# A change to a kernel

A Trainium2 kernel in Tile for eight cores. Each change is traced through the code before it is run; then its result is given, and at the end why.

## The inputs

From the reference program:

~~~python
kernel_name = 'mk_metaformer_d1_conv_nchw128_3f357b'
~~~

The reference program's inputs, by name, type and shape, before any split over the cores:

~~~text
x: bfloat16 [64, 128, 28, 28]
L0_conv_th_w: bfloat16 [32, 128]
L0_conv_th_s: bfloat16 [32]
L0_conv_th_b: bfloat16 [32]
L0_conv_ph_w: bfloat16 [32, 128]
L0_conv_ph_s: bfloat16 [32]
L0_conv_ph_b: bfloat16 [32]
L0_conv_ggs_w: bfloat16 [196, 1568]
L0_conv_ggs_s: bfloat16 [196]
L0_conv_ggs_b: bfloat16 [196]
L0_conv_gxs_w: bfloat16 [32, 128]
L0_conv_gxs_s: bfloat16 [32]
L0_conv_gxs_b: bfloat16 [32]
L0_conv_ws1_w: bfloat16 [49, 197]
L0_conv_ws1_s: bfloat16 [49]
L0_conv_ws1_b: bfloat16 [49]
L0_conv_ws2_w: bfloat16 [1, 49]
L0_conv_ws2_s: bfloat16 [1]
L0_conv_ws2_b: bfloat16 [1]
L0_conv_thc_w: bfloat16 [196, 784]
L0_conv_thc_s: bfloat16 [196]
L0_conv_thc_b: bfloat16 [196]
L0_conv_phc_w: bfloat16 [196, 784]
L0_conv_phc_s: bfloat16 [196]
L0_conv_phc_b: bfloat16 [196]
L0_conv_ggc_w: bfloat16 [32, 256]
L0_conv_ggc_s: bfloat16 [32]
L0_conv_ggc_b: bfloat16 [32]
L0_conv_gxc_w: bfloat16 [196, 784]
L0_conv_gxc_s: bfloat16 [196]
L0_conv_gxc_b: bfloat16 [196]
L0_conv_wc1_w: bfloat16 [8, 33]
L0_conv_wc1_s: bfloat16 [8]
L0_conv_wc1_b: bfloat16 [8]
L0_conv_wc2_w: bfloat16 [1, 8]
L0_conv_wc2_s: bfloat16 [1]
L0_conv_wc2_b: bfloat16 [1]
L0_ffn_router_w: bfloat16 [128, 8]
L0_ffn_router_b: bfloat16 [8]
L0_ffn_expert_w: bfloat16 [8, 128, 128]
L0_ffn_expert_b: bfloat16 [8, 128]
~~~

## The kernel

This version passes the check below.

~~~python
import numpy as np
import concourse.bass as bass
import concourse.tile as tile
from concourse import mybir
from concourse.libnrt import PhysicalAddress, get_dma_mask_from_physical, logical_to_physical_core_id
BF = mybir.dt.bfloat16
F32 = mybir.dt.float32
AF = mybir.ActivationFunctionType
ALU = mybir.AluOpType
AX = mybir.AxisListType
C = 128
S = 784
CH = 112
NJ = 7
HF = 392
NB = 8
GB = 4
NE = 8
MESH = ("core_a", "core_b", "hbm")
def input_shard_spec():
    return {"x": (MESH, None, None, None)}
def kernel(tc, ins, outs):
    nc = tc.nc
    from contextlib import ExitStack
    es = ExitStack()
    with es:
        _body(es, tc, nc, ins, outs[0])
class Clock:
    def __init__(self):
        self.free = {k: 0.0 for k in "TVAGS"}
        self.ready, self.seen = {}, {}
        self.last = 0.0
    def cost(self, eng, name, out, ins):
        n = 1
        for d in out.shape[1:]:
            n *= d
        if name == "dma_start":
            return (0.5 if eng == "G" else 0.4), 2.0
        if eng == "T":
            k = min(ins[0].shape[0], 128) if ins else 128
            share = 0.25 if k <= 32 or out.shape[0] <= 32 else 0.5 if out.shape[0] <= 64 and k > 64 else 1.0
            return max(0.06, n * 0.0006 * share), 0.25
        if eng == "A":
            return 0.13 + n * 0.00083, 0.2
        if eng == "G":
            return (0.2 + n * 0.00055, 0.2) if name == "partition_broadcast" else (0.1 + n * 0.002, 0.2)
        per = 0.00104
        if all(a.dtype == BF for a in [out, *ins]) and name == "tensor_tensor":
            per = 0.00054
        return 0.07 + n * per, 0.13
    def note(self, eng, name, args, kw):
        aps = [a for a in [*args, *kw.values()] if hasattr(a, "tensor") and hasattr(a, "shape")]
        if not aps:
            return
        out = kw.get("out", aps[0])
        ins = [a for a in aps if a is not out]
        t = self.free[eng]
        for a in aps:
            if name != "dma_start" or a is not out:
                t = max(t, self.ready.get(a.tensor.name, 0.0))
            if eng != "T" and name != "dma_start":
                t = max(t, self.seen.get(a.tensor.name, 0.0))
        dur, lat = self.cost(eng, name, out, ins)
        self.free[eng] = t + dur
        self.ready[out.tensor.name] = t + (0.0 if eng == "T" and name == "matmul" else dur + lat)
        if eng == "T":
            self.seen[out.tensor.name] = t + dur + lat
        else:
            self.seen.pop(out.tensor.name, None)
        self.last = max(self.last, t + dur + (0.0 if eng == "T" else lat))
class Engine:
    def __init__(self, eng, tag, clock):
        self._eng, self._tag, self._clock = eng, tag, clock
    def __getattr__(self, name):
        fn = getattr(self._eng, name)
        if not callable(fn):
            return fn
        def call(*args, **kw):
            res = fn(*args, **kw)
            self._clock.note(self._tag, name, args, kw)
            return res
        return call
class Plan:
    TIE = 0.4
    def __init__(self, clock):
        self.clock, self.todo, self.live, self.done = clock, {}, {}, {}
    def add(self, name, gen, after=(), on="T", rank=0, at=0.0):
        self.todo[name] = (gen, list(after), on, rank, at)
    def run(self, until=None):
        while True:
            for name, (gen, after, on, rank, at) in list(self.todo.items()):
                if all(k in self.done for k in after):
                    t = max([self.done[k] for k in after], default=at)
                    self.live[name] = [t, on, rank, gen() if callable(gen) else gen]
                    del self.todo[name]
            if until is not None and all(k in self.done for k in until):
                return
            if not self.live:
                return
            start = {k: max(v[0], self.clock.free[v[1]]) for k, v in self.live.items()}
            first = min(start.values())
            name = min((k for k in start if start[k] <= first + self.TIE), key=lambda k: (self.live[k][2], start[k]))
            cur = self.live[name]
            self.clock.last = 0.0
            try:
                next(cur[3])
                cur[0] = max(cur[0], self.clock.last)
            except StopIteration:
                self.done[name] = max(cur[0], self.clock.last)
                del self.live[name]
def _body(es, tc, nc, ins, out):
    W = {}
    for k, v in ins.items():
        W[k.replace("L0_conv_", "").replace("L0_ffn_", "")] = v
    def pool(name, bufs):
        return es.enter_context(tc.tile_pool(name=name, bufs=bufs))
    const = pool("const", 1)
    xp = pool("xp", 1)
    dram = es.enter_context(tc.tile_pool(name="dram", bufs=1, space=bass.MemoryType.DRAM))
    psum = es.enter_context(tc.tile_pool(name="psum", bufs=8, space=bass.MemoryType.PSUM))
    def ps32(shape):
        return psum.tile(shape, F32, tag="ps", name="ps")
    def ps16(shape):
        return psum.tile(shape, BF, tag="ps", name="psb")
    clock = Clock()
    V, A, G, T, SY = (
        Engine(e, k, clock) for e, k in ((nc.vector, "V"), (nc.scalar, "A"), (nc.gpsimd, "G"), (nc.tensor, "T"), (nc.sync, "S"))
    )
    ET = mybir.EngineType
    order = tc.manual_schedule(engines={ET.PE, ET.DVE, ET.Activation, ET.Pool})
    order.__enter__()
    smp = pool("smp", 2)
    xsp = pool("xsp", 1)
    xcp = pool("xcp", 8)
    tpp = pool("tpp", 2)
    ttp = pool("ttp", 2)
    ptp = pool("ptp", 1)
    yp = pool("yp", 4)
    hp = pool("hp", 2)
    x1p = pool("x1p", 2)
    sbp = pool("sbp", 1)
    raw_cm = tc.tile_pool(name="raw", bufs=1)
    raw = raw_cm.__enter__()
    idf = const.tile([C, C], F32, name="idf")
    G.memset(idf[:], 0.0)
    G.affine_select(out=idf[:], in_=idf[:], compare_op=ALU.not_equal, fill=1.0, base=0, pattern=[[-1, C]], channel_multiplier=1)
    vra = const.tile([12, 196], BF, name="vra")
    vrb = const.tile([8, 392], BF, name="vrb")
    V.memset(vra[:], 0.0)
    V.memset(vrb[:], 0.0)
    idb = const.tile([C, C], BF, name="idb")
    V.tensor_copy(idb[:], idf[:])
    cent = const.tile([C, C], BF, name="cent")
    V.tensor_scalar(cent[:], idf[:], 1.0 / C, None, ALU.subtract)
    mcol = const.tile([C, 1], BF, name="mcol")
    V.memset(mcol[:], 1.0 / C)
    centf = const.tile([C, C], F32, name="centf")
    V.tensor_scalar(centf[:], idf[:], 1.0 / C, None, ALU.subtract)
    I32 = mybir.dt.int32
    def rsqrt(dst, v, shape):
        h = smp.tile(shape, I32, name="rsq_h")
        w = smp.tile(shape, F32, name="rsq_w")
        V.tensor_scalar(h[:], v.bitcast(I32), 1, None, ALU.logical_shift_right)
        V.tensor_scalar(h[:], h[:], -1.0, float(0x5F1FFFF9), ALU.mult, ALU.add)
        y = h[:].bitcast(F32)
        for it, (k, c) in enumerate(((-0.703952253, 1.6819139087), (-0.5, 1.5))):
            V.tensor_tensor(w[:], y, y, ALU.mult)
            V.scalar_tensor_tensor(w[:], w[:], k, v, ALU.mult, ALU.mult)
            V.scalar_tensor_tensor(dst if it else y, w[:], c, y, ALU.add, ALU.mult)
    x_d = W["x"][:].rearrange("b c h w -> b c (h w)")
    xt = []
    for b in range(NB):
        xt.append(xp.tile([C, S], BF, name=f"x{b}"))
    for b in range(GB):
        (A if b % 2 else SY).dma_start(out=xt[b][:], in_=x_d[b])
    thw = raw.tile([96, C], BF, name="thw")
    A.dma_start(out=thw[0:32, :], in_=W["th_w"][:])
    A.dma_start(out=thw[32:64, :], in_=W["ph_w"][:])
    A.dma_start(out=thw[64:96, :], in_=W["gxs_w"][:])
    def row(eng, t, i, lo, name, slo=0, n=None):
        v = W[name][:]
        n = n or v.shape[0] - slo
        eng.dma_start(out=t[i : i + 1, lo : lo + n], in_=v[slo : slo + n].unsqueeze(0))
    ggw_a = raw.tile([100, 2 * S], BF, name="ggw_a")
    ggw_b = raw.tile([96, 2 * S], BF, name="ggw_b")
    ws1 = raw.tile([49, 197], BF, name="ws1")
    SY.dma_start(out=ggw_a[:], in_=W["ggs_w"][0:100, :])
    SY.dma_start(out=ggw_b[:], in_=W["ggs_w"][100:196, :])
    SY.dma_start(out=ws1[:], in_=W["ws1_w"][:])
    def rowk(eng, i, name, k, st):
        v = W[name][:]
        n = v.shape[0]
        eng.dma_start(
            out=vra[i : i + 1, 0 : k * st].rearrange("o (a q) -> o a q", a=k)[:, :, 0:n],
            in_=v.unsqueeze(0).unsqueeze(0).to_broadcast([1, k, n]),
        )
    for i, nm in enumerate(("th", "ph", "gxs")):
        rowk(G, 2 * i, nm + "_s", 4, 32)
        rowk(G, 2 * i + 1, nm + "_b", 4, 32)
    gsb = const.tile([C, 196], BF, name="gsb")
    G.dma_start(out=gsb[:], in_=W["ggs_s"][:].partition_broadcast(C))
    row(G, vra, 7, 0, "ggs_b")
    rowk(G, 8, "ws1_s", 2, 64)
    rowk(G, 9, "ws1_b", 2, 64)
    for q in range(2):
        G.dma_start(out=vra[10 + q : 11 + q, 64 * q : 64 * q + 49], in_=W["ws2_w"][:])
    sig4 = const.tile([C, 4], BF, name="sig4")
    for b in range(GB, NB):
        SY.dma_start(out=xt[b][:], in_=x_d[b])
    for i, nm in enumerate(("ws2_s", "ws2_b", "wc2_s", "wc2_b")):
        SY.dma_start(out=sig4[:, i : i + 1], in_=W[nm][:].partition_broadcast(C))
    wtn = raw.tile([C, 5, S], BF, name="wtn")
    SY.dma_start(out=wtn[:, 0, :], in_=W["thc_w"][0:128, :])
    SY.dma_start(out=wtn[:, 1, :], in_=W["phc_w"][0:128, :])
    SY.dma_start(out=wtn[0:68, 2, :], in_=W["thc_w"][128:196, :])
    SY.dma_start(out=wtn[68:128, 2, :], in_=W["gxc_w"][0:60, :])
    SY.dma_start(out=wtn[0:68, 3, :], in_=W["phc_w"][128:196, :])
    SY.dma_start(out=wtn[68:128, 3, :], in_=W["gxc_w"][60:120, :])
    SY.dma_start(out=wtn[0:76, 4, :], in_=W["gxc_w"][120:196, :])
    for k, sfx in ((0, "_s"), (1, "_b")):
        row(SY, vrb, k, 0, "thc" + sfx)
        row(SY, vrb, k, 196, "gxc" + sfx, 0, 60)
        row(SY, vrb, 2 + k, 0, "phc" + sfx)
        row(SY, vrb, 2 + k, 196, "gxc" + sfx, 60)
        row(SY, vrb, 4 + k, 0, "ggc" + sfx)
        row(SY, vrb, 4 + k, 128, "wc1" + sfx)
    SY.dma_start(out=vrb[6:7, 0:8], in_=W["wc2_w"][:])
    ggcw = raw.tile([32, 256], BF, name="ggcw")
    SY.dma_start(out=ggcw[:], in_=W["ggc_w"][:])
    wc1 = raw.tile([8, 33], BF, name="wc1")
    SY.dma_start(out=wc1[:], in_=W["wc1_w"][:])
    ew = raw.tile([C, NE, C], BF, name="ew")
    SY.dma_start(out=ew[:], in_=W["expert_w"][:].rearrange("e d c -> d e c"))
    rw = const.tile([C, NE], BF, name="rw")
    SY.dma_start(out=rw[:], in_=W["router_w"][:])
    rb = const.tile([CH, NE], BF, name="rb")
    SY.dma_start(out=rb[:], in_=W["router_b"][:].partition_broadcast(CH))
    bj = const.tile([CH, NJ, C], BF, name="bj")
    G.memset(bj[:], 0.0)
    gtp = const.tile([CH, 2, NJ, C], BF, name="gtp")
    G.memset(gtp[:], 0.0)
    for j in range(NJ):
        SY.dma_start(out=bj[56 + j : 112 : 7, j, :], in_=W["expert_b"][:])
    def transpose_to(dst, src, p, f, eng="v"):
        t = ps16([f, p])
        T.transpose(t[:], src, idb[0:p, 0:p])
        (V.tensor_copy if eng == "v" else A.copy)(dst, t[:])
    thT = const.tile([C, 96], BF, name="thT")
    va_c = const.tile([C, 12], F32, name="va_c")
    va_g = const.tile([96, 12], F32, name="va_g")
    vb_c = const.tile([C, 3, 8], F32, name="vb_c")
    late = {}
    def setup_mid():
        ggT = const.tile([CH, 2, NJ, 196], BF, name="ggT")
        late["ggT"] = ggT
        transpose_to(thT[:], thw[:], 96, C)
        for hf in range(2):
            for blk, (src, n, o0) in enumerate(((ggw_a, 100, 0), (ggw_b, 96, 100))):
                t = ps16([CH, NJ, 128])
                for j in range(NJ):
                    T.transpose(t[:, j, 0:n], src[:, hf * S + j * CH : hf * S + (j + 1) * CH], idb[0:n, 0:n])
                A.copy(ggT[:, hf, :, o0 : o0 + n], t[:, :, 0:n])
                yield 0.5
        t = ps16([C, 12])
        T.transpose(t[:], vra[:, 0:128], idb[0:12, 0:12])
        V.tensor_copy(va_c[:], t[:])
        t = ps16([96, 12])
        T.transpose(t[:], vra[:, 100:196], idb[0:12, 0:12])
        V.tensor_copy(va_g[:], t[:])
        w1a = const.tile([100, 64], BF, name="w1a")
        w1b = const.tile([96, 64], BF, name="w1b")
        w1g = const.tile([C, GB, 64], BF, name="w1g")
        G.memset(w1a[:], 0.0)
        G.memset(w1b[:], 0.0)
        G.memset(w1g[:], 0.0)
        transpose_to(w1a[:, 0:49], ws1[:, 1:101], 49, 100)
        transpose_to(w1b[:, 0:49], ws1[:, 101:197], 49, 96)
        wrep = const.tile([49, C], BF, name="wrep")
        V.tensor_copy(wrep[:], ws1[:, 0:1].to_broadcast([49, C]))
        t = ps32([C, 49])
        T.matmul(t[:], lhsT=wrep[:], rhs=idb[0:49, 0:49], start=True, stop=True)
        for b in range(GB):
            V.tensor_scalar(w1g[32 * b : 32 * b + 32, b, 0:49], t[32 * b : 32 * b + 32, :], 1.0 / 32, None, ALU.mult)
        sig_c = const.tile([C, 4], F32, name="sig_c")
        V.tensor_scalar(sig_c[:], sig4[:], 0.5, None, ALU.mult)
        ws2k = const.tile([C, 2], BF, name="ws2k")
        V.tensor_copy(ws2k[:], va_c[:, 10:12])
        wc2k = const.tile([8, 1], BF, name="wc2k")
        late.update(w1a=w1a, w1b=w1b, w1g=w1g, sig_c=sig_c, ws2k=ws2k, wc2k=wc2k)
        yield 0.2
    def setup_late():
        tpx = const.tile([CH, NJ, 5, 128], BF, name="tpx")
        late["tpx"] = tpx
        for blk in range(5):
            n = 76 if blk == 4 else 128
            t = ps16([CH, NJ, 128])
            for j in range(NJ):
                T.transpose(t[:, j, 0:n], wtn[0:n, blk, j * CH : (j + 1) * CH], idb[0:n, 0:n])
            (A.copy if blk % 2 else V.tensor_copy)(tpx[:, :, blk, 0:n], t[:, :, 0:n])
            yield 0.5
        t = ps16([C, 3, 8])
        for k in range(3):
            n = 128 if k < 2 else 76
            T.transpose(t[0:n, k, :], vrb[:, 128 * k : 128 * k + n], idb[0:8, 0:8])
            V.tensor_copy(vb_c[0:n, k, :], t[0:n, k, :])
        V.tensor_copy(late["wc2k"][:], vb_c[0:8, 0, 6:7])
        gcT = const.tile([C, 2, 32], BF, name="gcT")
        late["gcT"] = gcT
        for hf in range(2):
            transpose_to(gcT[:, hf, :], ggcw[:, hf * 128 : (hf + 1) * 128], 32, 128)
        c1T = const.tile([32, 8], BF, name="c1T")
        late["c1T"] = c1T
        transpose_to(c1T[:], wc1[:, 1:33], 8, 32)
        crep = const.tile([8, C], BF, name="crep")
        V.tensor_copy(crep[:], wc1[:, 0:1].to_broadcast([8, C]))
        t = ps32([C, 8])
        T.matmul(t[:], lhsT=crep[:], rhs=idb[0:8, 0:8], start=True, stop=True)
        c1m = const.tile([C, 8], BF, name="c1m")
        V.tensor_scalar(c1m[:], t[:], 1.0 / 196, None, ALU.mult)
        c1g = const.tile([C, 8], BF, name="c1g")
        idx = const.tile([C, 8], F32, name="idx")
        G.memset(idx[:], 1.0)
        G.affine_select(out=idx[:], in_=idx[:], compare_op=ALU.is_ge, fill=0.0, base=-68, pattern=[[0, 8]], channel_multiplier=1)
        V.tensor_tensor(c1g[:], c1m[:], idx[:], ALU.mult)
        late["c1m"], late["c1g"] = c1m, c1g
        ec = const.tile([C, NE, C], BF, name="ec")
        late["ec"] = ec
        for hf in range(2):
            t = ps32([C, 512])
            T.matmul(t[:], lhsT=cent[:], rhs=ew[:].rearrange("d e c -> d (e c)")[:, hf * 512 : (hf + 1) * 512], start=True, stop=True)
            A.copy(ec[:].rearrange("d e c -> d (e c)")[:, hf * 512 : (hf + 1) * 512], t[:])
        t = ps32([C, 8])
        T.matmul(t[:], lhsT=cent[:], rhs=rw[:], start=True, stop=True)
        wcf = const.tile([C, 8], F32, name="wcf")
        V.tensor_copy(wcf[:], t[:])
        late["wcf"] = wcf
        for g in range(2):
            rm = const.tile([C, GB, 35], BF, name=f"rm{g}")
            wcb = wcf[:].unsqueeze(1).to_broadcast([C, GB, 8])
            V.tensor_copy(rm[:, :, 3:11], wcb)
            V.tensor_tensor(rm[:, :, 19:27], wcb, rm[:, :, 3:11], ALU.subtract)
            late[f"rm{g}"] = rm
        rbf = const.tile([CH, 8], F32, name="rbf")
        V.tensor_copy(rbf[:], rb[:])
        late["rbf"] = rbf
        yield 0.6
    stt, xsq, x2 = {}, {}, {}
    rst, x1t, sigt, xcs, at = {}, {}, {}, {}, {}
    def squares(g, eng):
        for i in range(GB):
            b = g * GB + i
            xsq[b] = xsp.tile([C, S], BF, name=f"xsq{b}")
            if eng is A:
                A.activation(xsq[b][:], xt[b][:], AF.Square)
            else:
                eng.tensor_tensor(xsq[b][:], xt[b][:], xt[b][:], ALU.mult)
            yield 0.2
    def a_stats(g):
        st = smp.tile([CH, GB, NJ, 2], F32, name="st")
        rs = smp.tile([CH, GB, NJ], F32, name="rs")
        stt[g], rst[g] = st, rs
        sp = ps32([CH, GB, NJ, 2])
        for i in range(GB):
            b = g * GB + i
            for k, src in enumerate((xt[b], xsq[b])):
                for j in range(NJ):
                    T.matmul(sp[:, i, j, k : k + 1], lhsT=src[:, j * CH : (j + 1) * CH], rhs=mcol[:], start=True, stop=True)
                yield 0.5
        V.tensor_copy(st[:], sp[:])
        va = smp.tile([CH, GB * NJ], F32, name="va")
        st2 = st[:].rearrange("p b j k -> p (b j) k")
        V.tensor_tensor(va[:], st2[:, :, 0], st2[:, :, 0], ALU.mult)
        V.tensor_tensor(va[:], st2[:, :, 1], va[:], ALU.subtract)
        V.tensor_scalar(va[:], va[:], 0.0, 1e-6, ALU.max, ALU.add)
        yield 0.3
        rsqrt(rs[:].rearrange("p b j -> p (b j)"), va[:], [CH, GB * NJ])
        yield 1.0
    def a_ln(g):
        rs = rst[g]
        xcs[g] = []
        x1 = x1p.tile([CH, NJ, GB, C], BF, name="x1")
        x1t[g] = x1
        def norm(i):
            b = g * GB + i
            for lo, hi in ((0, 4), (4, 7)):
                tp = ps32([CH, hi - lo, C])
                for j in range(lo, hi):
                    T.matmul(tp[:, j - lo, :], lhsT=xt[b][:, j * CH : (j + 1) * CH], rhs=cent[:], start=True, stop=True)
                V.tensor_tensor(x1[:, lo:hi, i, :], tp[:], rs[:, i, lo:hi].unsqueeze(2).to_broadcast([CH, hi - lo, C]), ALU.mult)
        def back(i):
            cp = ps16([C, S])
            for j in range(NJ):
                T.transpose(cp[:, j * CH : (j + 1) * CH], x1[:, j, i, :], idb[0:CH, 0:CH])
            c_ = xcp.tile([C, S], BF, name="xc")
            A.copy(c_[:], cp[:])
            xcs[g].append(c_)
        norm(0)
        yield 0.6
        for i in range(1, GB):
            norm(i)
            yield 0.6
            back(i - 1)
            yield 0.5
        back(GB - 1)
        yield 0.5
    def a_gate(g):
        ggT, w1a, w1b, w1g, sig_c, ws2k = (late[k] for k in ("ggT", "w1a", "w1b", "w1g", "sig_c", "ws2k"))
        xc = xcs[g]
        pr, tt = [], []
        def toks(p):
            tp = ps16([CH, NJ, C])
            for j in range(NJ):
                T.transpose(tp[:, j, :], pr[p][:, j * CH : (j + 1) * CH], idb[:])
            s_ = ttp.tile([CH, NJ, C], BF, name=f"tt{p}")
            V.tensor_copy(s_[:], tp[:])
            tt.append(s_)
        for p in range(3):
            t_ = tpp.tile([C, S], BF, name=f"proj{p}")
            for hf in range(2):
                pp = ps32([C, HF])
                for i in range(GB):
                    T.matmul(pp[32 * i : 32 * i + 32, :], lhsT=thT[:, 32 * p : 32 * p + 32], rhs=xc[i][:, hf * HF : (hf + 1) * HF], start=True, stop=True)
                A.activation(t_[:, hf * HF : (hf + 1) * HF], pp[:], AF.Relu, bias=va_c[:, 2 * p + 1 : 2 * p + 2], scale=va_c[:, 2 * p : 2 * p + 1])
                yield 0.4
            pr.append(t_)
            if p:
                toks(p - 1)
                yield 0.5
        pp = ps32([C, 2, 196])
        for k in range(2):
            for j in range(NJ):
                T.matmul(pp[:, k, :], lhsT=tt[1 - k][:, j, :], rhs=ggT[:, k, j, :], start=(j == 0), stop=(j == NJ - 1))
            yield 0.7
        pt = ptp.tile([C, 2, 196], BF, name="pt")
        V.tensor_tensor(pt[:], pp[:], gsb[:].unsqueeze(1).to_broadcast([C, 2, 196]), ALU.mult)
        yield 0.3
        ya = [yp.tile([100, S], BF, name="ya") for _ in range(GB)]
        yb = [yp.tile([96, S], BF, name="yb") for _ in range(GB)]
        hh = [hp.tile([C, S], BF, name="h") for _ in range(2)]
        def half(hf, pair):
            sl = slice(hf * HF, (hf + 1) * HF)
            pp = ps32([C, HF])
            for k in range(3):
                for q in range(2):
                    i = 2 * pair + q
                    lhs, rhs = ((w1a[:], ya[i][:, sl]), (w1b[:], yb[i][:, sl]), (w1g[:, i, :], pr[2][:, sl]))[k]
                    T.matmul(pp[64 * q : 64 * q + 64, :], lhsT=lhs, rhs=rhs, start=(k == 0), stop=(k == 2))
            A.activation(hh[pair][:, sl], pp[:], AF.Relu, bias=va_c[:, 9:10], scale=va_c[:, 8:9])
        for hf in range(2):
            sl = slice(hf * HF, (hf + 1) * HF)
            for blk, (n, o0) in enumerate(((100, 0), (96, 100))):
                gps = [ps32([n, HF]) for _ in range(GB)]
                for k in range(2):
                    for i in range(GB):
                        T.matmul(gps[i][:], lhsT=pt[32 * i : 32 * i + 32, k, o0 : o0 + n], rhs=pr[k][32 * i : 32 * i + 32, sl], start=(k == 0), stop=(k == 1))
                for i in range(GB):
                    dst = (ya, yb)[blk][i]
                    bias = (va_c, va_g)[blk][0:n, 7:8]
                    if i % 2:
                        A.activation(dst[:, sl], gps[i][:], AF.Relu, bias=bias)
                    else:
                        V.tensor_scalar(dst[:, sl], gps[i][:], bias, 0.0, ALU.add, ALU.max)
                yield 1.1
                if hf and not blk:
                    for pair in range(2):
                        half(0, pair)
                        yield 0.6
        for pair in range(2):
            half(1, pair)
            yield 0.6
        sp = ps32([CH, 2, NJ, 2])
        for pair in range(2):
            for j in range(NJ):
                T.matmul(sp[:, pair, j, :], lhsT=hh[pair][:, j * CH : (j + 1) * CH], rhs=ws2k[:], start=True, stop=True)
            yield 0.5
        sg = smp.tile([CH, GB, NJ], F32, name="sg")
        sigt[g] = sg
        A.activation(sg[:].rearrange("p (a q) j -> p a j q", q=2), sp[:], AF.Tanh, bias=sig_c[0:CH, 1:2], scale=sig_c[0:CH, 0:1])
        V.tensor_scalar(sg[:], sg[:], 0.5, 0.5, ALU.mult, ALU.add)
        yield 0.3
        av = smp.tile([CH, GB, NJ], F32, name="av")
        at[g] = av
        x1 = x1t[g]
        for lo, hi in ((0, 4), (4, 7)):
            for i in range(GB):
                V.tensor_tensor(x1[:, lo:hi, i, :], x1[:, lo:hi, i, :], sg[:, i, lo:hi].unsqueeze(2).to_broadcast([CH, hi - lo, C]), ALU.mult)
                yield 0.5
        V.tensor_tensor(av[:], rst[g][:], sg[:], ALU.mult)
    gates, ctx = {}, {}
    def b_gate(g):
        tpx, gcT, c1T, c1m, c1g, sig_c = (late[k] for k in ("tpx", "gcT", "c1T", "c1m", "c1g", "sig_c"))
        x1 = x1t[g]
        vcb = lambda blk, k, n: vb_c[0:n, blk // 2, 2 * (blk % 2 if blk < 4 else 1) + k : 2 * (blk % 2 if blk < 4 else 1) + k + 1]
        sb = []
        for blk in range(5):
            n = 76 if blk == 4 else 128
            pp = ps32([n, GB * C])
            for j in range(NJ):
                T.matmul(pp[:], lhsT=tpx[:, j, blk, 0:n], rhs=x1[:, j].rearrange("p b c -> p (b c)"), start=(j == 0), stop=(j == NJ - 1))
                if j % 2:
                    yield 0.5
            s_ = sbp.tile([n, GB, C], BF, name=f"sb{blk}")
            A.activation(s_[:].rearrange("p b c -> p (b c)"), pp[:], AF.Relu, bias=vcb(blk, 1, n), scale=vcb(blk, 0, n))
            sb.append(s_)
            yield 0.4
        t1, p1, t2, p2, x3 = sb
        gc = []
        for k in range(2):
            (l1, l2), (r1, r2) = ((t1, t2), (p1, p2)) if k == 0 else ((p1, p2), (t1, t2))
            pp = ps32([C, GB, C])
            for i in range(GB):
                T.matmul(pp[:, i, :], lhsT=l1[:, i, :], rhs=r1[:, i, :], start=True, stop=False)
                T.matmul(pp[:, i, :], lhsT=l2[0:68, i, :], rhs=r2[0:68, i, :], start=False, stop=True)
            s_ = sbp.tile([C, GB * C], BF, name=f"gc{k}")
            (A.copy if k == 0 else V.tensor_copy)(s_[:], pp[:].rearrange("p b c -> p (b c)"))
            gc.append(s_)
            yield 0.6
        cps = []
        def tr(i):
            cp = ps16([C, S])
            for j in range(NJ):
                T.transpose(cp[:, j * CH : (j + 1) * CH], x1[:, j, i, :], idb[0:CH, 0:CH])
            cps.append(cp)
        fl = "p b c -> p (b c)"
        pw = ps32([8, GB * C])
        T.matmul(pw[:], lhsT=c1g[:], rhs=t2[:].rearrange(fl), start=True, stop=False)
        T.matmul(pw[:], lhsT=c1g[:], rhs=p2[:].rearrange(fl), start=False, stop=False)
        T.matmul(pw[:], lhsT=c1m[0:76, :], rhs=x3[:].rearrange(fl), start=False, stop=False)
        yield 0.8
        pp = ps32([32, GB * C])
        T.matmul(pp[:], lhsT=gcT[:, 0, :], rhs=gc[1][:], start=True, stop=False)
        T.matmul(pp[:], lhsT=gcT[:, 1, :], rhs=gc[0][:], start=False, stop=True)
        gj = sbp.tile([32, GB * C], BF, name="gj")
        A.activation(gj[:], pp[:], AF.Relu, bias=vb_c[0:32, 0, 5:6], scale=vb_c[0:32, 0, 4:5])
        yield 0.6
        tr(0)
        yield 0.4
        T.matmul(pw[:], lhsT=c1T[:], rhs=gj[:], start=False, stop=True)
        h2 = sbp.tile([8, GB * C], BF, name="h2")
        A.activation(h2[:], pw[:], AF.Relu, bias=vb_c[0:8, 1, 5:6], scale=vb_c[0:8, 1, 4:5])
        yield 0.4
        tr(1)
        yield 0.6
        pp = ps32([C, GB])
        for i in range(GB):
            T.matmul(pp[:, i : i + 1], lhsT=h2[:, i * C : (i + 1) * C], rhs=late["wc2k"][:], start=True, stop=True)
        gg = smp.tile([C, GB], F32, name="gg")
        A.activation(gg[:], pp[:], AF.Tanh, bias=sig_c[:, 3:4], scale=sig_c[:, 2:3])
        V.tensor_scalar(gg[:], gg[:], 0.5, 0.5, ALU.mult, ALU.add)
        yield 0.3
        rm = late[f"rm{g}"]
        rq = smp.tile([C, GB, 2], BF, name="rq")
        fr = smp.tile([C, GB, 10], F32, name="fr")
        V.tensor_tensor(fr[:, :, 2:10], late["wcf"][:].unsqueeze(1).to_broadcast([C, GB, 8]), gg[:].unsqueeze(2).to_broadcast([C, GB, 8]), ALU.mult)
        V.tensor_scalar(fr[:, :, 0], gg[:], 1.0 / C, None, ALU.mult)
        V.scalar_tensor_tensor(fr[:, :, 1], gg[:], 1.0 / C, gg[:], ALU.mult, ALU.mult)
        A.activation(rq[:, :, 0], fr[:, :, 0], AF.Copy, scale=2.0)
        A.activation(rm[:, :, 1], fr[:, :, 0], AF.Copy, scale=2.0)
        A.copy(rq[:, :, 1], fr[:, :, 1])
        cen = ps32([C, GB, 10])
        T.matmul(cen[:], lhsT=centf[:], rhs=fr[:], start=True, stop=True)
        yield 0.8
        V.tensor_copy(rm[:, :, 11:19], cen[:, :, 2:10])
        V.tensor_tensor(rm[:, :, 2], cen[:, :, 1], fr[:, :, 1], ALU.add)
        V.tensor_tensor(rm[:, :, 27:35], cen[:, :, 2:10], rm[:, :, 11:19], ALU.subtract)
        A.copy(rm[:, :, 0], cen[:, :, 0])
        q = smp.tile([CH, GB, NJ, 21], F32, name="q")
        yield
        for i in range(GB):
            b = g * GB + i
            qp = ps32([CH, NJ, 37])
            for j in range(NJ):
                sl = slice(j * CH, (j + 1) * CH)
                T.matmul(qp[:, j, 2:37], lhsT=xt[b][:, sl], rhs=rm[:, i, :], start=True, stop=True)
                T.matmul(qp[:, j, 0:2], lhsT=xsq[b][:, sl], rhs=rq[:, i, :], start=True, stop=True)
            A.copy(q[:, i], qp[:, :, 0:21])
            V.tensor_tensor(q[:, i, :, 5:21], q[:, i, :, 5:21], qp[:, :, 21:37], ALU.add)
            yield 1.1
        ctx[g] = (gg, q, cps, tr)
    def mix(g, i):
        b = g * GB + i
        gg, q, cps, tr = ctx[g]
        x2[b] = x2p.tile([C, S], BF, name="x2")
        V.scalar_tensor_tensor(x2[b][:], cps[i][:], gg[:, i : i + 1], xt[b][:], ALU.mult, ALU.add)
    def route(g):
        q = ctx[g][1]
        H = GB // 2
        a = at[g]
        m, ex2 = stt[g][:, :, :, 0], stt[g][:, :, :, 1]
        sh = [CH, GB, NJ]
        hs = range(2)
        bs = [slice(h * H, (h + 1) * H) for h in hs]
        sh8 = [CH, H, NJ, 8]
        def sm(name, s=sh):
            return smp.tile(s, F32, name=name)
        two = lambda name, s: [smp.tile(s, F32, name=name) for _ in hs]
        L, k1, l2 = two("L", sh8), two("k1", sh8), two("l2", sh8)
        mq, t1, mean2, e2 = sm("mq", [CH, GB, NJ, 2]), sm("t1"), sm("mean2"), sm("e2")
        b8 = lambda ap: ap.unsqueeze(3).to_broadcast(sh8)
        V.tensor_tensor(mq[:], q[:, :, :, 3:5], m.unsqueeze(3).to_broadcast([CH, GB, NJ, 2]), ALU.mult)
        V.tensor_tensor(t1[:], a[:], q[:, :, :, 2], ALU.mult)
        V.tensor_tensor(mq[:], q[:, :, :, 0:2], mq[:], ALU.subtract)
        V.tensor_tensor(mean2[:], t1[:], m, ALU.add)
        V.tensor_tensor(e2[:], a[:], mq[:, :, :, 1], ALU.mult)
        V.tensor_tensor(mean2[:], mean2[:], mean2[:], ALU.mult)
        V.tensor_tensor(e2[:], e2[:], mq[:, :, :, 0], ALU.add)
        V.tensor_tensor(mean2[:], ex2, mean2[:], ALU.subtract)
        V.tensor_tensor(e2[:], e2[:], a[:], ALU.mult)
        V.tensor_tensor(L[0][:], q[:, bs[0], :, 13:21], b8(a[:, bs[0]]), ALU.mult)
        V.tensor_tensor(e2[:], e2[:], mean2[:], ALU.add)
        V.tensor_tensor(L[1][:], q[:, bs[1], :, 13:21], b8(a[:, bs[1]]), ALU.mult)
        V.tensor_scalar(e2[:], e2[:], 0.0, 1e-5, ALU.max, ALU.add)
        yield
        for h in hs:
            V.tensor_tensor(L[h][:], L[h][:], q[:, bs[h], :, 5:13], ALU.add)
        r2 = sm("r2")
        rsqrt(r2[:].rearrange("p b j -> p (b j)"), e2[:].rearrange("p b j -> p (b j)"), [CH, GB * NJ])
        yield
        f8 = lambda t_: t_[:].rearrange("p b j e -> p (b j) e")
        f1 = lambda t_: t_[:].rearrange("p b j -> p (b j)")
        for h in hs:
            V.tensor_tensor(L[h][:], L[h][:], b8(r2[:, bs[h]]), ALU.mult)
        for h in hs:
            V.tensor_tensor(f8(L[h]), f8(L[h]), late["rbf"][:].unsqueeze(1).to_broadcast([CH, H * NJ, 8]), ALU.add)
        mx1, mx2, th = (two(nm, [CH, H, NJ]) for nm in ("mx1", "mx2", "th"))
        for h in hs:
            V.tensor_reduce(f1(mx1[h]), f8(L[h]), AX.X, ALU.max)
        yield
        for h in hs:
            V.tensor_tensor(k1[h][:], L[h][:], b8(mx1[h][:]), ALU.is_equal)
        for h in hs:
            V.scalar_tensor_tensor(l2[h][:], k1[h][:], -1e30, L[h][:], ALU.mult, ALU.add)
        yield
        for h in hs:
            V.tensor_reduce(f1(mx2[h]), f8(l2[h]), AX.X, ALU.max)
        for h in hs:
            V.tensor_tensor(mx1[h][:], mx2[h][:], mx1[h][:], ALU.subtract)
            A.activation(th[h][:], mx1[h][:], AF.Tanh, scale=0.5)
        yield
        for h in hs:
            V.tensor_tensor(L[h][:], L[h][:], b8(mx2[h][:]), ALU.is_ge)
        for h in hs:
            V.scalar_tensor_tensor(k1[h][:], k1[h][:], -2.0, L[h][:], ALU.mult, ALU.add)
        yield
        for h in hs:
            V.scalar_tensor_tensor(k1[h][:], k1[h][:], 0.5, b8(th[h][:]), ALU.mult, ALU.mult)
        for h in hs:
            V.scalar_tensor_tensor(l2[h][:], L[h][:], 0.5, k1[h][:], ALU.mult, ALU.add)
        for h in hs:
            gt = smp.tile([CH, H, 2, NE, NJ], BF, name="gt")
            gv = gt[:].rearrange("p b k e j -> p b k j e")
            A.copy(gv[:, :, 1], l2[h][:])
            V.tensor_tensor(gv[:, :, 0], l2[h][:], b8(r2[:, bs[h]]), ALU.mult)
            if g and not h:
                dst = gtp[:].rearrange("p s j (q r) -> p j s q r", r=32)[:, :, :, :, 0]
                V.tensor_tensor(
                    dst, l2[h][:, 0].rearrange("p j (s q) -> p j s q", s=2), r2[:, 0].unsqueeze(2).unsqueeze(3).to_broadcast([CH, NJ, 2, 4]), ALU.mult
                )
            for i in range(H):
                gates[g * GB + h * H + i] = gt[:, i]
        yield
    def mixes(g):
        tr = ctx[g][3]
        for i in range(GB):
            if i >= 2:
                tr(i)
            mix(g, i)
            yield
    def warm():
        w = smp.tile([C, 4], BF, name="warm")
        G.partition_broadcast(w[:], idb[0:1, 0:4])
        yield
    gTs, gbs = {}, {}
    def f_front(b):
        tp = ps16([CH, CH])
        T.transpose(tp[:], gates[b].rearrange("p k e j -> p (k e j)"), idb[0:CH, 0:CH])
        gT = smp.tile([CH, CH], BF, name="gT", bufs=4)
        A.copy(gT[:], tp[:])
        gTs[b] = gT
        if b == GB:
            for s_ in range(2):
                tq = ps16([C, S])
                for j in range(NJ):
                    T.transpose(tq[:, j * CH : (j + 1) * CH], gtp[:, s_, j, :], idb[0:CH, 0:CH])
                A.copy(gq[:, s_, :], tq[:])
        else:
            gr = gr4[32 * (b % 4) : 32 * (b % 4) + 1, :]
            G.dma_start(out=gr.rearrange("o (p t) -> o p t", t=CH), in_=gT[0:56, :])
        yield
    def f_spread(b):
        gb = gbp.tile([C, NE, S], BF, name="gb")
        if b == GB:
            for q in range(4):
                G.partition_broadcast(gb[:, 2 * q : 2 * q + 2].rearrange("p e s -> p (e s)"), gq[32 * q : 32 * q + 1].rearrange("o s t -> o (s t)"))
        else:
            G.partition_broadcast(gb[:].rearrange("p e s -> p (e s)"), gr4[32 * (b % 4) : 32 * (b % 4) + 1, :])
        gbs[b] = gb
        yield
    def f_mul(b):
        gb = gbs[b]
        for lo in range(0, NE, 2):
            V.tensor_tensor(gb[:, lo : lo + 2], gb[:, lo : lo + 2], x2[b][:].unsqueeze(1).to_broadcast([C, 2, S]), ALU.mult)
            yield
    def f_back(b):
        gb, gT = gbs[b], gTs[b]
        slot = (lambda e: e // 2 + 4 * (e % 2)) if b == GB else (lambda e: e)
        ec = late["ec"]
        ot = op.tile([C, S], BF, name="ot")
        pps = [ps32([C, HF]) for _ in range(2)]
        sls = [slice(hf * HF, (hf + 1) * HF) for hf in range(2)]
        for hf in range(2):
            T.matmul(pps[hf][:], lhsT=idb[:], rhs=x2[b][:, sls[hf]], start=True, stop=False)
            for j in range(NJ):
                lo, hi = max(j * CH, hf * HF), min((j + 1) * CH, (hf + 1) * HF)
                if lo < hi:
                    T.matmul(pps[hf][:, lo - hf * HF : hi - hf * HF], lhsT=bj[:, j, :], rhs=gT[:, lo - j * CH : hi - j * CH], start=False, stop=False)
            yield
        for e0 in (0, 4):
            for hf in range(2):
                for e in range(e0, e0 + 4):
                    T.matmul(pps[hf][:], lhsT=ec[:, slot(e), :], rhs=gb[:, e, sls[hf]], start=False, stop=(e == NE - 1))
                if e0:
                    A.copy(ot[:, sls[hf]], pps[hf][:])
                yield
        exchange(b, ot)
        yield
    def chain(*gens):
        for g_ in gens:
            yield from g_
    out_v = out[:].rearrange("(r i) c h w -> i r c (h w)", r=8)
    def peers(arm):
        lg = arm.logical
        first = lg - lg % 8
        phys = [logical_to_physical_core_id(first + r, arm.node_id_4, trn_type="TRN2") for r in range(8)]
        masks = [get_dma_mask_from_physical(p, phys[0]) for p in phys]
        return lg % 8, PhysicalAddress.from_phys(phys[0]), masks
    def exchange(b, ot):
        rv = rvs[b]
        for arm in tc.SwitchCoreId([mybir.EngineType.Pool, mybir.EngineType.SP], n=256):
            r, to, masks = peers(arm)
            if r == 0:
                cc.wait_entry_barrier(synchronizes=[rv[:]])
                nc.sync.dma_start(out=out_v[b, 0], in_=ot[:])
                cc.wait_inc(cc.sems[b], sum(bin(m).count("1") for m in masks[1:]), acquire=[rv[:]], expected_ns=3000)
                for lo, hi in ((1, 3), (3, 5), (5, 7), (7, 8)):
                    nc.sync.dma_start(out=out_v[b, lo:hi], in_=rv[lo:hi])
            else:
                cc.remote_dma(rv[r], ot[:], remote_sem=cc.sems[b], pid=to.pnc, routing_id=to.rid, dma_engine_mask=masks[r])
    rvs = [dram.tile([8, C, S], BF, name=f"rv{b}") for b in range(NB)]
    plan = Plan(clock)
    plan.add("st0", chain(squares(0, V), a_stats(0), a_ln(0)), rank=1)
    plan.add("mid", setup_mid(), rank=2, at=6.0)
    plan.add("sq1", squares(1, A), on="A", at=5.0)
    plan.add("ga0", lambda: a_gate(0), after=["st0", "mid"], rank=3)
    plan.add("late", setup_late(), after=["mid"], rank=4)
    plan.add("st1", lambda: chain(a_stats(1), a_ln(1)), after=["st0", "sq1"], rank=6)
    plan.run(until=["mid", "late"])
    raw_cm.__exit__(None, None, None)
    def pool2(name, bufs):
        return es.enter_context(tc.tile_pool(name=name, bufs=bufs, reuse_waits="tile"))
    gbp = pool2("gbp", 3)
    gr4 = gbp.tile([C, NE * S], BF, name="gr4", bufs=1)
    gq = gbp.tile([C, 2, S], BF, name="gq", bufs=1)
    x2p = pool2("x2p", 8)
    op = pool2("op", 3)
    with tc.collective(replica_groups=[list(range(8))], shared_outs=[rv[:] for rv in rvs], sems=NB) as cc:
        plan.add("wm", warm(), on="G")
        plan.add("ga1", lambda: a_gate(1), after=["st1", "ga0"], rank=7)
        for g in range(2):
            plan.add(f"b{g}", lambda g=g: b_gate(g), after=[f"ga{g}"] + (["b0"] if g else []), rank=(5, 8)[g])
            plan.add(f"m{g}", lambda g=g: mixes(g), after=[f"b{g}"], on="V", rank=(13, 14)[g])
            plan.add(f"r{g}", lambda g=g: route(g), after=[f"b{g}"], on="V", rank=5)
            for i in range(GB):
                b = g * GB + i
                ago = lambda k, n: [f"{k}{b - n}"] if b >= n else []
                plan.add(f"fr{b}", lambda b=b: f_front(b), after=[f"r{g}"] + ago("sp", 4) + ago("fr", 1), rank=6)
                plan.add(f"sp{b}", lambda b=b: f_spread(b), after=[f"fr{b | 1}"] + ago("sp", 1) + ago("bk", 3), on="G", rank=12)
                plan.add(f"mu{b}", lambda b=b: f_mul(b), after=[f"sp{b}", f"m{g}"] + ago("mu", 1), on="V", rank=15)
                plan.add(f"bk{b}", lambda b=b: f_back(b), after=[f"mu{b}"] + ago("bk", 1), rank=16)
        plan.run()
        order.__exit__(None, None, None)
~~~

## The check

Each version is built for the chip and then run in the instruction-level simulator with its race detector on. The run must end, and the outputs must be finite and agree with the reference within bounds. A version can fail by a data race, a semaphore race, a deadlock, NaN or inf, wrong values, a read of memory that it has not written, or a refusal by the build. The simulator fills memory that was never written with NaN and refuses most reads of bytes that still belong to an earlier tile. Tile gives a tile its slot at its first write; tiles of one tag take their slots in the order in which the code first writes them, while other ready work may be reordered; a deadlock over slots is found when the kernel is built.

## Change 1, to the kernel above

~~~diff
--- before.py
+++ after.py
@@ -15,6 +15,7 @@
 HF = 392
 NB = 8
 GB = 4
+UB = 2
 NE = 8
 MESH = ("core_a", "core_b", "hbm")
 def input_shard_spec():
@@ -138,7 +139,7 @@
     yp = pool("yp", 4)
     hp = pool("hp", 2)
     x1p = pool("x1p", 2)
-    sbp = pool("sbp", 1)
+    sbp = pool("sbp", 2)
     raw_cm = tc.tile_pool(name="raw", bufs=1)
     raw = raw_cm.__enter__()
     idf = const.tile([C, C], F32, name="idf")
@@ -158,8 +159,8 @@
     V.tensor_scalar(centf[:], idf[:], 1.0 / C, None, ALU.subtract)
     I32 = mybir.dt.int32
     def rsqrt(dst, v, shape):
-        h = smp.tile(shape, I32, name="rsq_h")
-        w = smp.tile(shape, F32, name="rsq_w")
+        h = smp.tile(shape, I32, name=f"rsq_h{shape[1]}")
+        w = smp.tile(shape, F32, name=f"rsq_w{shape[1]}")
         V.tensor_scalar(h[:], v.bitcast(I32), 1, None, ALU.logical_shift_right)
         V.tensor_scalar(h[:], h[:], -1.0, float(0x5F1FFFF9), ALU.mult, ALU.add)
         y = h[:].bitcast(F32)
@@ -487,19 +488,21 @@
                 yield 0.5
         V.tensor_tensor(av[:], rst[g][:], sg[:], ALU.mult)
     gates, ctx = {}, {}
-    def b_gate(g):
+    def b_gate(u):
         tpx, gcT, c1T, c1m, c1g, sig_c = (late[k] for k in ("tpx", "gcT", "c1T", "c1m", "c1g", "sig_c"))
-        x1 = x1t[g]
+        g, i0 = u // 2, UB * (u % 2)
+        us = slice(i0, i0 + UB)
+        x1 = x1t[g][:, :, us]
         vcb = lambda blk, k, n: vb_c[0:n, blk // 2, 2 * (blk % 2 if blk < 4 else 1) + k : 2 * (blk % 2 if blk < 4 else 1) + k + 1]
         sb = []
         for blk in range(5):
             n = 76 if blk == 4 else 128
-            pp = ps32([n, GB * C])
+            pp = ps32([n, UB * C])
             for j in range(NJ):
                 T.matmul(pp[:], lhsT=tpx[:, j, blk, 0:n], rhs=x1[:, j].rearrange("p b c -> p (b c)"), start=(j == 0), stop=(j == NJ - 1))
                 if j % 2:
                     yield 0.5
-            s_ = sbp.tile([n, GB, C], BF, name=f"sb{blk}")
+            s_ = sbp.tile([n, UB, C], BF, name=f"sb{blk}")
             A.activation(s_[:].rearrange("p b c -> p (b c)"), pp[:], AF.Relu, bias=vcb(blk, 1, n), scale=vcb(blk, 0, n))
             sb.append(s_)
             yield 0.4
@@ -507,67 +510,57 @@
         gc = []
         for k in range(2):
             (l1, l2), (r1, r2) = ((t1, t2), (p1, p2)) if k == 0 else ((p1, p2), (t1, t2))
-            pp = ps32([C, GB, C])
-            for i in range(GB):
+            pp = ps32([C, UB, C])
+            for i in range(UB):
                 T.matmul(pp[:, i, :], lhsT=l1[:, i, :], rhs=r1[:, i, :], start=True, stop=False)
                 T.matmul(pp[:, i, :], lhsT=l2[0:68, i, :], rhs=r2[0:68, i, :], start=False, stop=True)
-            s_ = sbp.tile([C, GB * C], BF, name=f"gc{k}")
+            s_ = sbp.tile([C, UB * C], BF, name=f"gc{k}")
             (A.copy if k == 0 else V.tensor_copy)(s_[:], pp[:].rearrange("p b c -> p (b c)"))
             gc.append(s_)
             yield 0.6
-        cps = []
-        def tr(i):
-            cp = ps16([C, S])
-            for j in range(NJ):
-                T.transpose(cp[:, j * CH : (j + 1) * CH], x1[:, j, i, :], idb[0:CH, 0:CH])
-            cps.append(cp)
         fl = "p b c -> p (b c)"
-        pw = ps32([8, GB * C])
+        pw = ps32([8, UB * C])
         T.matmul(pw[:], lhsT=c1g[:], rhs=t2[:].rearrange(fl), start=True, stop=False)
         T.matmul(pw[:], lhsT=c1g[:], rhs=p2[:].rearrange(fl), start=False, stop=False)
         T.matmul(pw[:], lhsT=c1m[0:76, :], rhs=x3[:].rearrange(fl), start=False, stop=False)
         yield 0.8
-        pp = ps32([32, GB * C])
+        pp = ps32([32, UB * C])
         T.matmul(pp[:], lhsT=gcT[:, 0, :], rhs=gc[1][:], start=True, stop=False)
         T.matmul(pp[:], lhsT=gcT[:, 1, :], rhs=gc[0][:], start=False, stop=True)
-        gj = sbp.tile([32, GB * C], BF, name="gj")
+        gj = sbp.tile([32, UB * C], BF, name="gj")
         A.activation(gj[:], pp[:], AF.Relu, bias=vb_c[0:32, 0, 5:6], scale=vb_c[0:32, 0, 4:5])
         yield 0.6
-        tr(0)
-        yield 0.4
         T.matmul(pw[:], lhsT=c1T[:], rhs=gj[:], start=False, stop=True)
-        h2 = sbp.tile([8, GB * C], BF, name="h2")
+        h2 = sbp.tile([8, UB * C], BF, name="h2")
         A.activation(h2[:], pw[:], AF.Relu, bias=vb_c[0:8, 1, 5:6], scale=vb_c[0:8, 1, 4:5])
         yield 0.4
-        tr(1)
-        yield 0.6
-        pp = ps32([C, GB])
-        for i in range(GB):
+        pp = ps32([C, UB])
+        for i in range(UB):
             T.matmul(pp[:, i : i + 1], lhsT=h2[:, i * C : (i + 1) * C], rhs=late["wc2k"][:], start=True, stop=True)
-        gg = smp.tile([C, GB], F32, name="gg")
+        gg = smp.tile([C, UB], F32, name="gg")
         A.activation(gg[:], pp[:], AF.Tanh, bias=sig_c[:, 3:4], scale=sig_c[:, 2:3])
         V.tensor_scalar(gg[:], gg[:], 0.5, 0.5, ALU.mult, ALU.add)
         yield 0.3
-        rm = late[f"rm{g}"]
-        rq = smp.tile([C, GB, 2], BF, name="rq")
-        fr = smp.tile([C, GB, 10], F32, name="fr")
-        V.tensor_tensor(fr[:, :, 2:10], late["wcf"][:].unsqueeze(1).to_broadcast([C, GB, 8]), gg[:].unsqueeze(2).to_broadcast([C, GB, 8]), ALU.mult)
+        rm = late[f"rm{g}"][:, us]
+        rq = smp.tile([C, UB, 2], BF, name="rq")
+        fr = smp.tile([C, UB, 10], F32, name="fr")
+        V.tensor_tensor(fr[:, :, 2:10], late["wcf"][:].unsqueeze(1).to_broadcast([C, UB, 8]), gg[:].unsqueeze(2).to_broadcast([C, UB, 8]), ALU.mult)
         V.tensor_scalar(fr[:, :, 0], gg[:], 1.0 / C, None, ALU.mult)
         V.scalar_tensor_tensor(fr[:, :, 1], gg[:], 1.0 / C, gg[:], ALU.mult, ALU.mult)
         A.activation(rq[:, :, 0], fr[:, :, 0], AF.Copy, scale=2.0)
         A.activation(rm[:, :, 1], fr[:, :, 0], AF.Copy, scale=2.0)
         A.copy(rq[:, :, 1], fr[:, :, 1])
-        cen = ps32([C, GB, 10])
+        cen = ps32([C, UB, 10])
         T.matmul(cen[:], lhsT=centf[:], rhs=fr[:], start=True, stop=True)
         yield 0.8
         V.tensor_copy(rm[:, :, 11:19], cen[:, :, 2:10])
         V.tensor_tensor(rm[:, :, 2], cen[:, :, 1], fr[:, :, 1], ALU.add)
         V.tensor_tensor(rm[:, :, 27:35], cen[:, :, 2:10], rm[:, :, 11:19], ALU.subtract)
         A.copy(rm[:, :, 0], cen[:, :, 0])
-        q = smp.tile([CH, GB, NJ, 21], F32, name="q")
-        yield
-        for i in range(GB):
-            b = g * GB + i
+        q = smp.tile([CH, UB, NJ, 21], F32, name="q")
+        yield
+        for i in range(UB):
+            b = UB * u + i
             qp = ps32([CH, NJ, 37])
             for j in range(NJ):
                 sl = slice(j * CH, (j + 1) * CH)
@@ -576,18 +569,15 @@
             A.copy(q[:, i], qp[:, :, 0:21])
             V.tensor_tensor(q[:, i, :, 5:21], q[:, i, :, 5:21], qp[:, :, 21:37], ALU.add)
             yield 1.1
-        ctx[g] = (gg, q, cps, tr)
-    def mix(g, i):
-        b = g * GB + i
-        gg, q, cps, tr = ctx[g]
-        x2[b] = x2p.tile([C, S], BF, name="x2")
-        V.scalar_tensor_tensor(x2[b][:], cps[i][:], gg[:, i : i + 1], xt[b][:], ALU.mult, ALU.add)
-    def route(g):
-        q = ctx[g][1]
-        H = GB // 2
-        a = at[g]
-        m, ex2 = stt[g][:, :, :, 0], stt[g][:, :, :, 1]
-        sh = [CH, GB, NJ]
+        ctx[u] = (gg, q, x1)
+    def route(u):
+        q = ctx[u][1]
+        H = UB // 2
+        g, i0 = u // 2, UB * (u % 2)
+        us = slice(i0, i0 + UB)
+        a = at[g][:, us]
+        m, ex2 = stt[g][:, us, :, 0], stt[g][:, us, :, 1]
+        sh = [CH, UB, NJ]
         hs = range(2)
         bs = [slice(h * H, (h + 1) * H) for h in hs]
         sh8 = [CH, H, NJ, 8]
@@ -595,17 +585,17 @@
             return smp.tile(s, F32, name=name)
         two = lambda name, s: [smp.tile(s, F32, name=name) for _ in hs]
         L, k1, l2 = two("L", sh8), two("k1", sh8), two("l2", sh8)
-        mq, t1, mean2, e2 = sm("mq", [CH, GB, NJ, 2]), sm("t1"), sm("mean2"), sm("e2")
+        mq, t1, mean2, e2 = sm("mq", [CH, UB, NJ, 2]), sm("t1"), sm("mean2"), sm("e2")
         b8 = lambda ap: ap.unsqueeze(3).to_broadcast(sh8)
-        V.tensor_tensor(mq[:], q[:, :, :, 3:5], m.unsqueeze(3).to_broadcast([CH, GB, NJ, 2]), ALU.mult)
-        V.tensor_tensor(t1[:], a[:], q[:, :, :, 2], ALU.mult)
+        V.tensor_tensor(mq[:], q[:, :, :, 3:5], m.unsqueeze(3).to_broadcast([CH, UB, NJ, 2]), ALU.mult)
+        V.tensor_tensor(t1[:], a, q[:, :, :, 2], ALU.mult)
         V.tensor_tensor(mq[:], q[:, :, :, 0:2], mq[:], ALU.subtract)
         V.tensor_tensor(mean2[:], t1[:], m, ALU.add)
-        V.tensor_tensor(e2[:], a[:], mq[:, :, :, 1], ALU.mult)
+        V.tensor_tensor(e2[:], a, mq[:, :, :, 1], ALU.mult)
         V.tensor_tensor(mean2[:], mean2[:], mean2[:], ALU.mult)
         V.tensor_tensor(e2[:], e2[:], mq[:, :, :, 0], ALU.add)
         V.tensor_tensor(mean2[:], ex2, mean2[:], ALU.subtract)
-        V.tensor_tensor(e2[:], e2[:], a[:], ALU.mult)
+        V.tensor_tensor(e2[:], e2[:], a, ALU.mult)
         V.tensor_tensor(L[0][:], q[:, bs[0], :, 13:21], b8(a[:, bs[0]]), ALU.mult)
         V.tensor_tensor(e2[:], e2[:], mean2[:], ALU.add)
         V.tensor_tensor(L[1][:], q[:, bs[1], :, 13:21], b8(a[:, bs[1]]), ALU.mult)
@@ -614,7 +604,7 @@
         for h in hs:
             V.tensor_tensor(L[h][:], L[h][:], q[:, bs[h], :, 5:13], ALU.add)
         r2 = sm("r2")
-        rsqrt(r2[:].rearrange("p b j -> p (b j)"), e2[:].rearrange("p b j -> p (b j)"), [CH, GB * NJ])
+        rsqrt(r2[:].rearrange("p b j -> p (b j)"), e2[:].rearrange("p b j -> p (b j)"), [CH, UB * NJ])
         yield
         f8 = lambda t_: t_[:].rearrange("p b j e -> p (b j) e")
         f1 = lambda t_: t_[:].rearrange("p b j -> p (b j)")
@@ -647,24 +637,27 @@
         for h in hs:
             V.scalar_tensor_tensor(l2[h][:], L[h][:], 0.5, k1[h][:], ALU.mult, ALU.add)
         for h in hs:
-            gt = smp.tile([CH, H, 2, NE, NJ], BF, name="gt")
+            gt = smp.tile([CH, H, 2, NE, NJ], BF, name="gt", bufs=4)
             gv = gt[:].rearrange("p b k e j -> p b k j e")
             A.copy(gv[:, :, 1], l2[h][:])
             V.tensor_tensor(gv[:, :, 0], l2[h][:], b8(r2[:, bs[h]]), ALU.mult)
-            if g and not h:
+            if u == 2 and not h:
                 dst = gtp[:].rearrange("p s j (q r) -> p j s q r", r=32)[:, :, :, :, 0]
                 V.tensor_tensor(
                     dst, l2[h][:, 0].rearrange("p j (s q) -> p j s q", s=2), r2[:, 0].unsqueeze(2).unsqueeze(3).to_broadcast([CH, NJ, 2, 4]), ALU.mult
                 )
             for i in range(H):
-                gates[g * GB + h * H + i] = gt[:, i]
-        yield
-    def mixes(g):
-        tr = ctx[g][3]
-        for i in range(GB):
-            if i >= 2:
-                tr(i)
-            mix(g, i)
+                gates[u * UB + h * H + i] = gt[:, i]
+        yield
+    def mixes(u):
+        gg, q, x1 = ctx[u]
+        for i in range(UB):
+            b = UB * u + i
+            cp = ps16([C, S])
+            for j in range(NJ):
+                T.transpose(cp[:, j * CH : (j + 1) * CH], x1[:, j, i, :], idb[0:CH, 0:CH])
+            x2[b] = x2p.tile([C, S], BF, name="x2")
+            V.scalar_tensor_tensor(x2[b][:], cp[:], gg[:, i : i + 1], xt[b][:], ALU.mult, ALU.add)
             yield
     def warm():
         w = smp.tile([C, 4], BF, name="warm")
@@ -674,7 +667,7 @@
     def f_front(b):
         tp = ps16([CH, CH])
         T.transpose(tp[:], gates[b].rearrange("p k e j -> p (k e j)"), idb[0:CH, 0:CH])
-        gT = smp.tile([CH, CH], BF, name="gT", bufs=4)
+        gT = smp.tile([CH, CH], BF, name="gT", bufs=NB)
         A.copy(gT[:], tp[:])
         gTs[b] = gT
         if b == GB:
@@ -766,16 +759,16 @@
     with tc.collective(replica_groups=[list(range(8))], shared_outs=[rv[:] for rv in rvs], sems=NB) as cc:
         plan.add("wm", warm(), on="G")
         plan.add("ga1", lambda: a_gate(1), after=["st1", "ga0"], rank=7)
-        for g in range(2):
-            plan.add(f"b{g}", lambda g=g: b_gate(g), after=[f"ga{g}"] + (["b0"] if g else []), rank=(5, 8)[g])
-            plan.add(f"m{g}", lambda g=g: mixes(g), after=[f"b{g}"], on="V", rank=(13, 14)[g])
-            plan.add(f"r{g}", lambda g=g: route(g), after=[f"b{g}"], on="V", rank=5)
-            for i in range(GB):
-                b = g * GB + i
-                ago = lambda k, n: [f"{k}{b - n}"] if b >= n else []
-                plan.add(f"fr{b}", lambda b=b: f_front(b), after=[f"r{g}"] + ago("sp", 4) + ago("fr", 1), rank=6)
-                plan.add(f"sp{b}", lambda b=b: f_spread(b), after=[f"fr{b | 1}"] + ago("sp", 1) + ago("bk", 3), on="G", rank=12)
-                plan.add(f"mu{b}", lambda b=b: f_mul(b), after=[f"sp{b}", f"m{g}"] + ago("mu", 1), on="V", rank=15)
-                plan.add(f"bk{b}", lambda b=b: f_back(b), after=[f"mu{b}"] + ago("bk", 1), rank=16)
+        for u in range(NB // UB):
+            ago = lambda k, n, u=u: [f"{k}{u - n}"] if u >= n else []
+            plan.add(f"b{u}", lambda u=u: b_gate(u), after=[f"ga{u // 2}"] + ago("b", 1) + ago("m", 2) + ago("r", 2), rank=(5, 5.5, 8, 8.5)[u])
+            plan.add(f"m{u}", lambda u=u: mixes(u), after=[f"b{u}"], on="V", rank=(13, 14)[u // 2])
+            plan.add(f"r{u}", lambda u=u: route(u), after=[f"b{u}"] + ago("r", 1), on="V", rank=5)
+        for b in range(NB):
+            ago = lambda k, n, b=b: [f"{k}{b - n}"] if b >= n else []
+            plan.add(f"fr{b}", lambda b=b: f_front(b), after=[f"r{b // UB}"] + ago("sp", 4) + ago("fr", 1), rank=6)
+            plan.add(f"sp{b}", lambda b=b: f_spread(b), after=[f"fr{b | 1}"] + ago("sp", 1) + ago("bk", 3), on="G", rank=12)
+            plan.add(f"mu{b}", lambda b=b: f_mul(b), after=[f"sp{b}", f"m{b // UB}"] + ago("mu", 1), on="V", rank=15)
+            plan.add(f"bk{b}", lambda b=b: f_back(b), after=[f"mu{b}"] + ago("bk", 1), rank=16)
         plan.run()
         order.__exit__(None, None, None)
~~~

### Trace

1. Hunks in order.
 - `UB = 2` is added.
 - `sbp` goes from 1 to 2 slots per tag.
 - The `rsqrt` temporaries take names carrying `shape[1]`.
 - `b_gate(u)` works on two images, using slices of `x1t`, `rm` and halved `sb*`, `gc*`, `gj`, `h2`, `gg`, `rq`, `fr`, `q`. The held PSUM tiles `cps` and the helper `tr` go.
 - `route(u)` uses H = 1, slices of `at` and `stt`, and `gt` with 4 slots. The `gtp` write moves to `u == 2 and not h`.
 - `mixes(u)` transposes and mixes in one step.
 - `gT` goes from 4 to 8 slots.
 - The plan has four `b`, `m`, `r` items with new dependencies.

2. Slices. For u = 0, 1, 2, 3, `g, i0 = u // 2, UB * (u % 2)` gives (0,0), (0,2), (1,0), (1,2). `x1t[g][:, :, us]` is [112, 7, 2, 128]. `x1[:, j]` is [112, 2, 128] with image step 128 and channel step 1, so `p b c -> p (b c)` merges to 256 columns. Output `pp` is [n, 256] fp32, 1 KiB, inside one 2 KiB bank. `b = UB * u + i` gives 0..7 once each. The weights and `vcb` columns do not depend on the image count.

3. Does `rm` hold all 35 columns for each half? `setup_late` writes 3:11 and 19:27 for all four images. Unit u writes columns 1, 2, 0, 11:19 and 27:35 of `[:, us]`, before its own `rhs=rm[:, i, :]`. The other half is read only by the other unit. Every byte read has a writer.

4. PSUM accumulation. In `gc`, image i opens and closes its group before i+1 starts in that bank, in disjoint 128-column ranges. The Trainium skill's page on PSUM says a first matmul clears written bits of the whole bank and not data, so finished image 0 keeps its values. `pw` stays open over yields, but owns a whole bank as a live tile. `qp` holds closed single-matmul groups only.

5. `smp` tags with two slots: can `gg`, `q`, `rq`, `fr` of unit 2 overwrite unit 0 too early, or block for ever? `gg` of unit 0 is last read by `mixes(0)`, `q` by `route(0)`. Item b2 lists `ago("m", 2) + ago("r", 2)`, so m0 and r0; b3 lists m1 and r1. Those readers are therefore issued before unit 2's first write. `rq` and `fr` die inside `b_gate`, and `ago("b", 1)` keeps the `b` items sequential. This closes.

6. `sbp`: two slots of half size. Per partition, before: 5×1024 + 2×1024 + 1024 + 1024 = 9216 bytes; after: 2×4608 = 9216. Unit 2 reuses slot 0 after b0 has fully issued. No growth.

7. `rsqrt`. `a_stats` calls it with [112, 28], `route` with [112, 14]. The names become `rsq_h28` and `rsq_h14`, so the two shapes no longer share slots; the growth is about 2×2×14×4 = 224 bytes. Each call runs within one plan step, and its writes and reads use the same handles.

8. `route`. `a` is now an AP, and all uses changed from `a[:]` to `a`; `a[:, bs[0]]` is [112, 1, 7], broadcast to `sh8` = [112, 1, 7, 8]. `q[:, bs[h], :, 5:13]` has the same shape. `f8` gives [112, 7, 8], matching `[CH, H * NJ, 8]`. `L`, `k1`, `l2`, `mx1`, `mx2`, `th` make two tiles per call in two slots. `ago("r", 1)` makes calls sequential, so unit 1's first writes come after unit 0's last reads in issue order.

9. `gt`: eight tiles, four slots. `gates[u * UB + h * H + i]` with H = 1 yields 0, 1 | 2, 3 | 4, 5 | 6, 7. The fifth tile, in r2, needs `gates[0]` released by the transpose in `f_front(0)`. Could r2 be issued before fr0 and leave Activation waiting on a PE instruction behind it? b2 needs r0, as does fr0. When both are live, fr0's time is no later and its rank 6 is below 8, so fr0 goes first. fr1 follows with only fr0 left to wait for, while b2 has many steps before r2. Even with a late fr1, its transpose needs only `gates[1]` and a PSUM slot, neither of which comes from r2. For r3, fr2 and fr3 stand likewise against b3, which waits for r1. No cycle appears.

10. `gtp`: the special case is b == GB = 4. u = 2, h = 0 gives gate 4, and `l2[0][:, 0]`, `r2[:, 0]` are that image. `f_front(4)` is after `r2`, so its read of `gtp` follows the write. Zero columns come from the early memset. The index matches the old g = 1, h = 0, image 0.

11. PSUM slots: 8 under one tag, with PE, DVE and Activation issued in code order. A lock needs more tiles live than slots at one point. Held over yields: `pp`, `pw` or `cen` in the single running `b` (1, plus 1 transient), `pps` in a single `f_back` (2), a projection or statistics tile in `a_gate(1)` or st1 (1 each). The biggest transient is four `gps`, evacuated within their step, when `a_gate` holds nothing else. Ordering helps too: bk items are sequential. b 1 + bk 2 + gates 4 is 7, and st1 has ended before ga1 starts; ga0 has ended before b0 starts, hence before any bk. With b0 or b1 and st1's `sp`, the sum stays below 8 as well. The removed `cps` used to hold up to four across items; `mixes` now writes `cp` and reads it in one step.

12. `mixes(u)`: PE writes `cp` [128, 784] bf16, 1568 bytes, in one bank, from `x1` that `a_gate(g)` finished scaling. DVE reads `cp` from PSUM, one PSUM tensor input, with `xt` in SBUF and `gg` as a pointer scalar written in `b_gate`. The output is bf16 in SBUF. `x2p` has 8 slots for 8 tiles, and `mu{b}` waits on `m{b // UB}`. `x1p` never gets a third tile, so `x1` stays in place for u = 2, 3.

13. `gT` with 8 slots never reuses one; the growth is 4×224 = 896 bytes. The `gr4` row `32 * (b % 4)` is still guarded by `ago("sp", 4)`. For b = 5, row 32 is rewritten after sp1.

14. Plan cycles. b0 → m0, r0, b1 → b2 (also ga1) → b3. fr0, fr1 need r0; sp0 needs fr1; fr4 needs r2 and sp0; sp4 needs fr5 and bk1; bk1 needs mu1 and m0. None of r2 or b2 needs a bk item, so nothing loops. Names are registered with per-iteration defaults (`u=u`, `b=b`). All eight `bk` items run in sequence, so `exchange` keeps its order and semaphores `cc.sems[b]` are untouched.

15. Weighing. The riskiest new access is r2's write to the reused `gt` slot, closed by the read in `f_front(0)`, whose plan item is met before b2. Next is the reuse of `gg` and `q`, closed by `ago("m", 2) + ago("r", 2)`. Arithmetic per image is unchanged and every moved read has its writer. The forecast is a pass, with the remaining doubt in slot waits under the fixed engine order.

Verdict before the run: it passes the check (chance of passing: 87 in 100).

### Result

The version passed the check.

## Why change 1 passed

A near version deadlocked:

~~~text
concourse.bass_interp.DeadlockException: Deadlock detected!
Tile gT_2474 (needed by I-2475, InstTensorCopy from kernel.py::80) is waiting for a slot of tag 'gT' (without tag= or offset=, a tile's tag is its name) of pool 'smp' (bufs=4); all of that tag's slots are held by gT_1508, gT_1632, gT_1654, gT_2442.
If the tiles on a line above must be live at the same time, raise bufs= for their tag or give some of them another tag.
Core 0, ins I-2476, InstDMACopy from kernel.py::80 deadlocked waiting for instruction I-2475, InstTensorCopy from kernel.py::80 to complete in instruction I-2476
[cut]
~~~

From that version to this one:

~~~diff
--- before.py
+++ after.py
@@ -668,5 +668,5 @@
         tp = ps16([CH, CH])
         T.transpose(tp[:], gates[b].rearrange("p k e j -> p (k e j)"), idb[0:CH, 0:CH])
-        gT = smp.tile([CH, CH], BF, name="gT", bufs=4)
+        gT = smp.tile([CH, CH], BF, name="gT", bufs=NB)
         A.copy(gT[:], tp[:])
         gTs[b] = gT
~~~

The place most easily broken is the lifetime of `gT`. `f_front(b)` writes one `gT` per image, and `f_back(b)` still reads it in `rhs=gT[:, lo - j * CH : hi - j * CH]`. The plan lets `fr{b}` run far ahead: it needs only `r{b // UB}`, `ago("sp", 4)` and `ago("fr", 1)`, with no `bk` item. So `fr4` needs `sp0` but not `bk0`, and `fr5` needs `sp1` but not `bk1`.

With four slots the first write of image b's `gT` (b from 4 on) can come in code order before `f_back(b - 4)` has been issued. The copy `A.copy(gT[:], tp[:])` then waits for a slot whose release lies in later instructions of a fixed engine order.

The near version, differing only in `bufs=4`, shows this: tile `gT_2474` waits for a slot of tag `gT` while `gT_1508`, `gT_1632`, `gT_1654` and `gT_2442` hold all four. The waiter is not image 4: the next instruction, I-2476, is a DMA that waits for the copy, and `f_front(4)` starts no DMA. Images 1 to 4 as holders and image 5 as waiter are likely, since the message names no image. `bufs=NB` gives eight slots for eight tiles, so no `gT` waits for a slot.

The kernel before the change also had `bufs=4`. There all of group 1's fronts waited on the single `r1`, after the four-image `b1` at rank 8, which likely gave each `f_back(b - 4)` time to be issued before `f_front(b)`.

On a chip. No chip run of this version is shown, and a pass in the simulator leaves that open.

The trace in hindsight. The forecast was right, but the deciding line got only a growth count. Step 13, "`gT` with 8 slots never reuses one", is true (eight tiles; 4×224 = 896 bytes). Step 15 weighs `gt`, `gg` and `q` and passes over `gT`: the near run fails on `gT`, whose last reader is `f_back`, and no `fr{b}` item awaits `bk{b - 4}`.

Step 11's "`gates` 4 is 7" stands: 1 + 2 + 4 is 7, which covers the four `gps` of `a_gate(1)` beside a `bk`, and the transient tiles of `b`, `mixes` and `f_front` are made and read within steps of their own.

Step 9's order of fr0 before b2 follows from the dependencies and the ranks, but that of fr1 before r2 rests on modelled clock times. Its fallback for "a late fr1" is unsound: r2's `A.copy` would hold Activation until fr1's transpose, and PE work ahead of that transpose may need Activation instructions behind the copy. The pass settles the slot doubts.

To carry over. When a unit of work is split so that its producers can be issued earlier under a fixed engine order, compare each tag's slot count with the tiles whose last readers no plan dependency puts before the next write.
